# A change to a kernel

A Trainium2 kernel in raw Bass. Each change is traced through the code before it is run; then its result is given, and at the end why.

## The inputs

From the reference program:

~~~python
kernel_name = 'mk_decoder_postln_d1_seqx_r4_370b8a'
~~~

The reference program's inputs, by name, type and shape:

~~~text
x: float32 [2, 512, 1024]
ctx_4096: float32 [2, 1024, 1024]
L0_attn_w_q: float32 [1024, 4096]
L0_attn_w_k: float32 [1024, 1024]
L0_attn_w_v: float32 [1024, 1024]
L0_attn_w_o: float32 [4096, 1024]
L0_attn_w_lq: float32 [1024, 256]
L0_attn_w_lk: float32 [256, 4096]
L0_attn_w_lv: float32 [1024, 4096]
L0_attn_w_lo: float32 [4096, 1024]
L0_xattn_x1_scale: float32 [1]
L0_xattn_x1_zp: float32 [1]
L0_xattn_x2_scale: float32 [1]
L0_xattn_x2_zp: float32 [1]
L0_ffn_weight: float32 [1024, 1024]
~~~

## The kernel

This version passes the check below. Parts that the changes do not touch are left out, as marked.

~~~python
from contextlib import ExitStack
import numpy as np
import concourse.bass as bass
from concourse import mybir
ALU = mybir.AluOpType
ACT = mybir.ActivationFunctionType
F32 = mybir.dt.float32
F32R = mybir.dt.float32r
BF16 = mybir.dt.bfloat16
RMAX = bass.bass_isa.ReduceOp.max
P = 128
B, S, D = 2, 512, 1024
H, KVH, HD = 32, 8, 128
HG = H // KVH
LAT = 256
SC = 1024
FFN = 1024
KT = D // P
TT = S // P
N = 512
EPS = 1e-5
# ... lines 22 to 24 left out
QMIN, QMAX = 0.0, 255.0
ROUND = 1.5 * 2.0 ** 23
FP8_MAX, ABS_EPS = 448.0, 1e-12
# ... lines 28 to 31 left out
RAW, SPLIT = 4, 6
# ... lines 33 to 36 left out
UNITS = 8
# ... lines 38 to 40 left out
SPW = 1280
# ... lines 42 to 63 left out
def program(nc, wstream, xt, x, ctxt, wf, cos, sin, mask, ident, quant, out):
    ctx = ExitStack()
    with ctx:
# ... lines 67 to 123 stand in the diff
        v_raw = scratch[:, 2048:2560]
        x_raw = [scratch[:, 1024 * i:1024 * (i + 1)] for i in range(2)]
        BANK_A = [ctx.enter_context(nc.psum_tensor(f"bank_a{i}", [P, N], F32)) for i in range(4)]
        BANK_B = [ctx.enter_context(nc.psum_tensor(f"bank_b{i}", [P, N], F32)) for i in range(4)]
# ... lines 128 to 132 left out
        raw_in = [sem(f"raw_in{s}") for s in range(RAW)]
# ... lines 134 to 154 left out
        pT_ready = sem("pT_ready")
        pT_hi_done, pT_lo_done = sem("pT_hi_done"), sem("pT_lo_done")
# ... lines 157 to 178 stand in the diff
        w_max, x_max = sem("w_max"), sem("x_max")
        w_all, x_all = sem("w_all"), sem("x_all")
        wf_clipped, wf_hi_done, wf_lo_done = sem("wf_clipped"), sem("wf_hi_done"), sem("wf_lo_done")
# ... lines 182 to 184 left out
        y_done, y_out = sem("y_done"), sem("y_out")
        def wait(eng, s, value):
            if not isinstance(value, int) or value > 0:
                eng.wait_ge(s, value)
# ... lines 189 to 197 left out
        def _(sp):
            def load(b, g, c, pos, n):
                slot = RAW_SLOT[pos]
                if RAW_BACK[n]:
# ... lines 202 to 213 stand in the diff
            for table, src in ((cos_sb, cos), (sin_sb, sin), (mask_sb, mask), (ident_sb, ident)):
                sp.dma_start(table[:], src).then_inc(consts_in, 16)
            for b in range(B):
                if b == 0:
# ... lines 218 to 223 stand in the diff
                        sp.wait_ge(x1_out, 16 * TT * b)
                        load_acc(b)
# ... lines 226 to 254 stand in the diff
            def low(b, g, c, pos):
                pool.wait_ge(hi_done, chunk(b, g, c) + 1)
# ... lines 257 to 262 stand in the diff
                for c in range(CHUNKS):
                    low(b, 0, c, c)
                with pool.Fori(1, KVH) as g:
                    for c in range(CHUNKS):
# ... lines 267 to 280 stand in the diff
                r, s = RAW_SLOT[pos], SPLIT_SLOT[pos]
                steps = g - n[0]
                act.wait_ge(raw_in[r], 16 * (RAW_USE[n[1]] + steps * RAW_PER_GROUP[r]))
                if SPLIT_BACK[n[1]]:
                    act.wait_ge(chunk_used, chunk(b, g, c) - SPLIT_BACK[n[1]] + 1)
                nc.scalar.activation(w_hi[:, s], w_raw[:, r], ACT.Copy).then_inc(hi_done, 1)
# ... lines 287 to 311 left out
            def exponentials(G, u):
                for i, (_, _, at, w) in enumerate(TRI):
                    act.wait_ge(masked, 4 * (UNITS * G + u) + i + 1)
                    part = probs[:, u % 2, at:at + w]
                    nc.scalar.activation(part, part, ACT.Exp, bias=row_min[:, u % 2, i:i + 1], scale=-1.0,
                                         accum_out=row_sum[:, u % 2, i:i + 1]).then_inc(exped, 1)
            def pT_high(G, u):
                for i, (bank, at, w) in enumerate(PT_BANKS):
                    act.wait_ge(pT_ready, 3 * (UNITS * G + u) + i + 1)
                    nc.scalar.activation(pT_hi[:, at:at + w], BANK_B[bank][:, 0:w], ACT.Copy).then_inc(pT_hi_done, 1)
            def o_high(G, u):
                act.wait_ge(o_ready, UNITS * G + u + 1)
                nc.scalar.activation(o_hi[:, u], BANK_B[3][:], ACT.Copy).then_inc(o_hi_done, 1)
# ... lines 325 to 334 stand in the diff
                    high_ahead(b, g, c, tg)
                    if c == 1 and tg:
                        o_high(G - 1, UNITS - 1)
                    if 2 <= c < 6:
                        rotated_high(G, c - 2, lk_hi[:, c - 2])
                    if c == 6:
                        act.wait_ge(chunk_used, chunk(b, g, C_Q))
                        nc.scalar.activation(v_raw, BANK_B[1][:], ACT.Copy).then_inc(v_copied, 1)
                    if c == 7:
                        rotated_high(G, 4, k_hi[:])
                    if c == 9:
# ... lines 346 to 351 stand in the diff
                        rotated_high(G, c - 10, q_hi[:, c - 15])
                    if c == C_PREV:
                        for t in range(TT):
                            act.wait_ge(*bank_done(lv_ready, G, t, chunk(b, g, C_PREV)))
                            nc.scalar.activation(lv_hi[:, t], BANK_B[t][:], ACT.Copy).then_inc(lv_hi_done, 1)
# ... lines 357 to 367 left out
            for b in range(B):
# ... lines 369 to 374 left out
                for l in range(2):
                    act.wait_ge(*((chunk_used, chunk(b, 0, 0)) if l else (lq_ready, b + 1)))
                    nc.scalar.activation(lq_hi[:, l], BANK_A[l][:], ACT.Copy).then_inc(lq_hi_done, 1)
# ... lines 378 to 380 left out
                o_high(KVH * (b + 1) - 1, UNITS - 1)
                for c in range(C_TAIL):
                    high_ahead(b, KVH, c, KVH)
# ... lines 384 to 416 stand in the diff
                    nc.scalar.activation(x2T_hi[:, i, N * half:N * (half + 1)], BANK_B[2 * (i % 2) + half][:],
                                         ACT.Copy).then_inc(x2T_hi_done, 1)
            x2T_high(0)
            for i in range(NT):
# ... lines 421 to 424 left out
        def _(dve):
# ... lines 426 to 438 left out
            def mask_scores(G, u):
                for i, (_, bank, at, w) in enumerate(TRI):
                    col = at - N * bank
# ... lines 442 to 447 left out
            def normalise(G, u):
# ... lines 449 to 451 left out
                for i, (_, _, at, w) in enumerate(TRI):
                    part = probs[:, u % 2, at:at + w]
                    nc.vector.tensor_scalar(part, part, row_inv[:, u % 2, i:i + 1], None,
                                            ALU.mult).then_inc(normed, 1)
            def pT_low(G, u):
                for i, (bank, at, w) in enumerate(PT_BANKS):
                    dve.wait_ge(pT_hi_done, 3 * (UNITS * G + u) + i + 1)
                    nc.vector.tensor_tensor(pT_lo[:, at:at + w], BANK_B[bank][:, 0:w],
                                            pT_hi[:, at:at + w].bitcast(F32), ALU.subtract).then_inc(pT_lo_done, 1)
            def o_low(G, u):
                dve.wait_ge(o_hi_done, UNITS * G + u + 1)
                nc.vector.tensor_tensor(o_lo[:, u], BANK_B[3][:], o_hi[:, u].bitcast(F32),
                                        ALU.subtract).then_inc(o_lo_done, 1)
            def add_part(b, p, half, used, first):
                if first:
                    dve.wait_ge(acc_in, 16 * (b + 1))
                for t in range(TT):
                    dve.wait_ge(*bank_done(part_ready, p, t, used))
                    if not first:
# ... lines 471 to 476 stand in the diff
                    for half in range(2):
                        dve.wait_ge(added, 4 * (p + half) + t + 1)
                        nc.vector.bn_stats(stats[:, t, half], acc[:, t, N * half:N * (half + 1)]).then_inc(ln_stats, 1)
                    dve.wait_ge(ln_stats, 2 * (TT * b + t + 1))
                    nc.vector.bn_aggr(moments[:, t], stats[:, t].rearrange("p a n -> p (a n)")).then_inc(ln_moments, 1)
                for t in range(TT):
                    dve.wait_ge(ln_root, TT * b + t + 1)
                    nc.vector.reciprocal(spread[:, t:t + 1], spread[:, t:t + 1]).then_inc(ln_inv, 1)
                    dve.wait_ge(ln_inv, TT * b + t + 1)
                    nc.vector.tensor_scalar(acc[:, t], acc[:, t], moments[:, t, 0:1], spread[:, t:t + 1],
                                            ALU.subtract, ALU.mult).then_inc(ln_done, 1)
            def group(b, g, first):
# ... lines 489 to 493 left out
                for i in range(ROPES):
# ... lines 495 to 500 left out
                    if i == HG:
                        rotated_low(G, i, hi, lo)
                        dve.wait_ge(v_hi_done, G + 1)
# ... lines 504 to 512 stand in the diff
                                            ALU.subtract).then_inc(lv_lo_done, 1)
                mask_scores(G, 0)
                normalise(G, 0)
                mask_scores(G, 1)
                for u in range(UNITS):
# ... lines 518 to 523 left out
                        add_part(b, p + u // 2, u // 2 - 2, chunk(b, g, C_PREV + 4 + 2 * u), first)
                    if u + 1 < UNITS:
# ... lines 526 to 538 stand in the diff
                        x_low(0, quarter)
                for l in range(2):
                    dve.wait_ge(lq_hi_done, 2 * b + l + 1)
                    nc.vector.tensor_tensor(lq_lo[:, l], BANK_A[l][:], lq_hi[:, l].bitcast(F32),
# ... lines 543 to 548 stand in the diff
                o_low(KVH * (b + 1) - 1, UNITS - 1)
                p = 4 * KVH * (b + 1) - 2
                for half in range(2):
                    if b + 1 < B:
# ... lines 553 to 673 stand in the diff
                for half in range(2):
                    dve.wait_ge(x2T_hi_done, 2 * i + half + 1)
                    part = slice(N * half, N * (half + 1))
                    nc.vector.tensor_tensor(x2T_lo[:, i, part], BANK_B[2 * (i % 2) + half][:],
                                            x2T_hi[:, i, part].bitcast(F32), ALU.subtract).then_inc(x2T_lo_done, 1)
            dve.wait_ge(wf_lo_done, KT)
# ... lines 680 to 682 left out
            for i in range(NT):
                if i + 2 < NT:
                    clip_x2(i + 2)
                if i + 1 < NT:
# ... lines 687 to 693 stand in the diff
                moments_of(i, NT + i)
                layernorm(i, NT + i, y_done)
        @block.tensor
        def _(pe):
# ... lines 698 to 706 left out
            def scores(G, u):
# ... lines 708 to 714 left out
                for i, (qt, bank, at, w) in enumerate(TRI):
# ... lines 716 to 720 left out
                    col = at - N * bank
# ... lines 722 to 771 left out
            def group(b, g, first):
# ... lines 773 to 839 left out
                def own(i):
# ... lines 841 to 844 left out
                def part(i):
# ... lines 846 to 859 left out
            for b in range(B):
# ... lines 861 to 882 left out
                pe.wait_ge(o_lo_done, UNITS * KVH * (b + 1))
                for i in range(C_TAIL):
                    output(b, KVH, i, TAIL_POS + i, i, p, 4, lambda t: (added, 4 * (p - 1) + t + 1))
            def column_sums(b):
                for half in range(2):
# ... lines 888 to 894 stand in the diff
            def transpose_q1(i):
                pe.wait_ge(q1_done, i + 1)
                if i >= 2:
                    pe.wait_ge(q1T_done, i - 1)
                for k in range(KT):
                    last = nc.tensor.transpose(BANK_B[i % 2][:].bitcast(BF16)[:, P * k:P * (k + 1)],
                                               q1[:, i % 2, P * k:P * (k + 1)], ident_b[:])
                last.then_inc(q1T_ready, 1)
            def cross_product(i):
                pe.wait_ge(q1T_done, i + 1)
                for half in range(2):
                    if i >= 2:
                        pe.wait_ge(cross_read, 2 * (i - 2) + half + 1)
                    for k in range(KT):
                        last = nc.tensor.matmul(BANK_A[2 * (i % 2) + half][:], q1T[:, i % 2, P * k:P * (k + 1)],
                                                q2[:, KT * (i // TT) + k, N * half:N * (half + 1)],
                                                start=k == 0, stop=k == KT - 1)
                for k in range(KT):
                    last = nc.tensor.matmul(BANK_B[3][:, i:i + 1], q1T[:, i % 2, P * k:P * (k + 1)], ones[:, 0:1],
# ... lines 914 to 929 stand in the diff
                for half in range(2):
                    if i >= 2:
                        pe.wait_ge(x2T_lo_done, 2 * (i - 2) + half + 1)
# ... lines 933 to 939 stand in the diff
                if i + 1 < NT:
                    transpose_x2(i + 1)
                pe.wait_ge(x2T_lo_done, 2 * (i + 1))
                if i == 0:
                    pe.wait_ge(wf_lo_done, KT)
                for half in range(2):
                    if i >= 2:
                        pe.wait_ge(ffn_read, 2 * (i - 2) + half + 1)
                    part = slice(N * half, N * (half + 1))
# ... lines 949 to 954 left out
def kernel(x, ctx_4096, L0_attn_w_q, L0_attn_w_k, L0_attn_w_v, L0_attn_w_o, L0_attn_w_lq, L0_attn_w_lk,
# ... lines 956 to 979 left out
    freqs = np.outer(np.arange(S, dtype=np.float32), inv_freq).T
    cos = np.concatenate([np.cos(freqs)] * 2).astype(np.float32)
    sin = np.concatenate([np.sin(freqs), -np.sin(freqs)]).astype(np.float32)
    mask = np.zeros((P, S), np.float32)
# ... lines 984 to 992 stand in the diff
    args = {}
    for name, a in arrays.items():
        arrays[name] = np.ascontiguousarray(a)
        args[name] = nc.dram_tensor(name, a.shape, mybir.dt.from_np(a.dtype), kind="ExternalInput").ap()
# ... lines 997 to 1001 left out
~~~

## The check

Each version is built for the chip and then run in the instruction-level simulator with its race detector on. The run must end, and the outputs must be finite and agree with the reference within bounds. A version can fail by a data race, a semaphore race, a deadlock, NaN or inf, wrong values, a read of memory that it has not written, or a refusal by the build. The simulator fills memory that was never written with NaN and refuses most reads of bytes that still belong to an earlier tile.

## Change 1, to the kernel above

~~~diff
--- before.py
+++ after.py
@@ -67,57 +67,61 @@
         def sem(name):
             return ctx.enter_context(nc.semaphore(name))
         x1_dram = nc.dram_tensor("x1_scratch", (B, P, TT, D), F32, kind="Internal").ap()
+        q2_dram = nc.dram_tensor("q2_scratch", (2 * B * KT, P, N), BF16, kind="Internal").ap()
+        NT = B * TT
+        def sb(name, shape, dt, stack=ctx):
+            return stack.enter_context(nc.sbuf_tensor(name, shape, dt))
+        cos_sb, sin_sb, mask_sb = (sb(n, [P, S], F32) for n in ("cos_sb", "sin_sb", "mask_sb"))
+        ident_sb = sb("ident_sb", [P, P], F32)
+        ones, ident_b = sb("ones", [P, P], BF16), sb("ident_b", [P, P], BF16)
+        row_min, row_sum, row_inv = (sb(n, [P, 2, TT], F32) for n in ("row_min", "row_sum", "row_inv"))
+        stats = sb("stats", [P, NT, 2, 6], F32)
+        moments = sb("moments", [P, NT, 2], F32)
+        spread, shift = sb("spread", [P, NT], F32), sb("shift", [P, NT], F32)
+        row_abs = sb("row_abs", [P, NT], F32)
+        qv = sb("qv", [P, 4], F32)
+        sc = sb("sc", [P, 32], F32)
+        stage = sb("stage", [P, N], F32)
+        stage_q = sb("stage_q", [P, N], BF16)
         with ExitStack() as mem:
-            def sb(name, shape, dt):
-                return mem.enter_context(nc.sbuf_tensor(name, shape, dt))
-            xT_hi, xT_lo = (sb(n, [P, KT, S], F32R) for n in ("xT_hi", "xT_lo"))
-            acc = sb("acc", [P, TT, D], F32)
-            lq_hi, lq_lo = (sb(n, [P, 2, S], F32R) for n in ("lq_hi", "lq_lo"))
-            k_hi, k_lo = (sb(n, [P, S], F32R) for n in ("k_hi", "k_lo"))
-            v_hi, v_lo = (sb(n, [P, TT, HD], F32R) for n in ("v_hi", "v_lo"))
-            q_hi, q_lo = (sb(n, [P, HG, S], F32R) for n in ("q_hi", "q_lo"))
-            lk_hi, lk_lo = (sb(n, [P, HG, S], F32R) for n in ("lk_hi", "lk_lo"))
-            lv_hi, lv_lo = (sb(n, [P, TT, HG * HD], F32R) for n in ("lv_hi", "lv_lo"))
-            o_hi, o_lo = (sb(n, [P, UNITS, S], F32R) for n in ("o_hi", "o_lo"))
-            probs = sb("probs", [P, 2, SPW], F32)
-            pT_hi, pT_lo = (sb(n, [P, SPW], F32R) for n in ("pT_hi", "pT_lo"))
-            w_raw = sb("w_raw", [P, RAW, N], F32)
-            w_hi, w_lo = (sb(n, [P, SPLIT, N], F32R) for n in ("w_hi", "w_lo"))
-            cos_sb, sin_sb, mask_sb = (sb(n, [P, S], F32) for n in ("cos_sb", "sin_sb", "mask_sb"))
-            ident_sb = sb("ident_sb", [P, P], F32)
-            row_min, row_sum, row_inv = (sb(n, [P, 2, TT], F32) for n in ("row_min", "row_sum", "row_inv"))
-            stats = sb("stats", [P, TT, 2, 6], F32)
-            moments = sb("moments", [P, TT, 2], F32)
-            spread = sb("spread", [P, TT], F32)
-            eps_sb = sb("eps_sb", [P, 1], F32)
-        NT = B * TT
+            xT_hi, xT_lo = (sb(n, [P, KT, S], F32R, mem) for n in ("xT_hi", "xT_lo"))
+            lq_hi, lq_lo = (sb(n, [P, 2, S], F32R, mem) for n in ("lq_hi", "lq_lo"))
+            k_hi, k_lo = (sb(n, [P, S], F32R, mem) for n in ("k_hi", "k_lo"))
+            v_hi, v_lo = (sb(n, [P, TT, HD], F32R, mem) for n in ("v_hi", "v_lo"))
+            q_hi, q_lo = (sb(n, [P, HG, S], F32R, mem) for n in ("q_hi", "q_lo"))
+            lk_hi, lk_lo = (sb(n, [P, HG, S], F32R, mem) for n in ("lk_hi", "lk_lo"))
+            lv_hi, lv_lo = (sb(n, [P, TT, HG * HD], F32R, mem) for n in ("lv_hi", "lv_lo"))
+            probs = sb("probs", [P, 2, SPW], F32, mem)
+            pT_hi, pT_lo = (sb(n, [P, SPW], F32R, mem) for n in ("pT_hi", "pT_lo"))
+            acc = sb("acc", [P, TT, D], F32, mem)
+            o_hi, o_lo = (sb(n, [P, UNITS, S], F32R, mem) for n in ("o_hi", "o_lo"))
+            w_raw = sb("w_raw", [P, RAW, N], F32, mem)
+            w_hi, w_lo = (sb(n, [P, SPLIT, N], F32R, mem) for n in ("w_hi", "w_lo"))
+        AHEAD_OF_ACC = 2 * (KT * S + 2 * S + 2 * S + 3 * HG * S + SPW) + 2 * SPW
+        OF_ACC = TT * D
         with ExitStack() as mem:
-            def sb(name, shape, dt):
-                return mem.enter_context(nc.sbuf_tensor(name, shape, dt))
-            xs = sb("xs", [P, NT, D], F32)
-            wf_hi, wf_lo = (sb(n, [P, KT, FFN], F32R) for n in ("wf_hi", "wf_lo"))
-            qv = sb("qv", [P, 4], F32)
-            sc = sb("sc", [P, 32], F32)
-            ident_f = sb("ident_f", [P, P], F32)
-            stats2 = sb("stats2", [P, NT, 2, 6], F32)
-            moments2 = sb("moments2", [P, NT, 2], F32)
-            spread2 = sb("spread2", [P, NT], F32)
-            row_abs, w_abs = sb("row_abs", [P, NT], F32), sb("w_abs", [P, KT], F32)
-            with ExitStack() as own:
-                def sb1(name, shape, dt):
-                    return own.enter_context(nc.sbuf_tensor(name, shape, dt))
-                raw = sb1("raw", [P, KT, D], F32)
-                q2 = sb1("q2", [P, B * KT, D], BF16)
-                q1_f = sb1("q1_f", [P, 2, D], F32)
-                q1 = sb1("q1", [P, 2, D], BF16)
-                q1T = sb1("q1T", [P, 2, D], BF16)
-                cross = sb1("cross", [P, 2, D], F32)
-                corr = sb1("corr", [P, B, D], F32)
-                ones = sb1("ones", [P, P], BF16)
-                ident_b = sb1("ident_b", [P, P], BF16)
-            with ExitStack() as own:
-                x2T_hi, x2T_lo = (own.enter_context(nc.sbuf_tensor(n, [P, NT, D], F32R)) for n in ("x2T_hi", "x2T_lo"))
-                clipped = own.enter_context(nc.sbuf_tensor("clipped", [P, 2, D], F32))
+            xs = sb("xs", [P, TT, D], F32, mem)
+            wf_raw = sb("wf_raw", [P, KT, D], F32, mem)
+            q2 = sb("q2", [P, B * KT, D], BF16, mem)
+            q1_f = sb("q1_f", [P, D], F32, mem)
+            q1 = sb("q1", [P, 2, D], BF16, mem)
+            q1T = sb("q1T", [P, 2, D], BF16, mem)
+            cross = sb("cross", [P, 2, D], F32, mem)
+            x1_corr = sb("x1_corr", [P, 2, D], F32, mem)
+            corr = sb("corr", [P, B, D], F32, mem)
+        with ExitStack() as mem:
+            sb("ahead_of_wf", [P, AHEAD_OF_ACC + OF_ACC], F32, mem)
+            wf_hi, wf_lo = (sb(n, [P, KT, FFN], F32R, mem) for n in ("wf_hi", "wf_lo"))
+        with ExitStack() as mem:
+            sb("ahead_of_x2T", [P, TT * D], F32, mem)
+            x2T_hi, x2T_lo = (sb(n, [P, NT, D], F32R, mem) for n in ("x2T_hi", "x2T_lo"))
+            clipped = sb("clipped", [P, 2, D], F32, mem)
+        def tile(i):
+            return xs[:, i] if i < TT else acc[:, i - TT]
+        IS1, IS2, Z1, Z2, RZ1, RZ2, D1, D2, S12, KD, ND1, ND2, RS = range(13)
+        XS, WS, INV, C1, C2, C3, EPS_AT, W_PART, W_RUN, W_ALL, X_PART, X_ALL = range(13, 25)
+        def col(c):
+            return sc[:, c:c + 1]
         scratch = probs[:].rearrange("p a n -> p (a n)")
         rope_a = [scratch[:, 1024 * i:1024 * i + 512] for i in range(2)]
         rope_b = [scratch[:, 1024 * i + 512:1024 * i + 1024] for i in range(2)]
@@ -157,22 +161,30 @@
         o_ready, o_hi_done, o_lo_done = sem("o_ready"), sem("o_hi_done"), sem("o_lo_done")
         part_ready = sem("part_ready")
         added = sem("added")
-        eps_set = sem("eps_set")
         ln_stats, ln_moments = sem("ln_stats"), sem("ln_moments")
         ln_root, ln_inv, ln_done = sem("ln_root"), sem("ln_inv"), sem("ln_done")
         x1_out = sem("x1_out")
-        qv_in, ident_in = sem("qv_in"), sem("ident_in")
-        ctx_in = [sem(f"ctx_in{k}") for k in range(KT)]
-        xs_in = sem("xs_in")
+        qv_in = sem("qv_in")
+        stage_in = sem("stage_in")
+        affine = sem("affine")
+        piece_clipped = sem("piece_clipped")
+        q2_done = sem("q2_done")
+        q2_out = sem("q2_out")
+        w_part_done, w_run_done = sem("w_part_done"), sem("w_run_done")
+        q2_in = [sem(f"q2_in{n}") for n in range(B * KT)]
+        xs_in = [sem(f"xs_in{t}") for t in range(TT)]
+        wf_in = [sem(f"wf_in{k}") for k in range(KT)]
         scalars = sem("scalars")
         tables = sem("tables")
         dve_step = sem("dve_step")
-        affine = sem("affine")
-        q2_done = sem("q2_done")
+        q1_shifted = sem("q1_shifted")
         q1_done = sem("q1_done")
         q1T_ready, q1T_done = sem("q1T_ready"), sem("q1T_done")
         colsum_ready, corr_done = sem("colsum_ready"), sem("corr_done")
-        rowsum_ready = sem("rowsum_ready")
+        rowsum_ready, rowsum_read = sem("rowsum_ready"), sem("rowsum_read")
+        x1_corr_done = sem("x1_corr_done")
+        cross_summed = sem("cross_summed")
+        shifts_ready = sem("shifts_ready")
         cross_read = sem("cross_read")
         moments_ready, roots_ready = sem("moments_ready"), sem("roots_ready")
         x2_done = sem("x2_done")
@@ -202,12 +214,22 @@
                     sp.wait_ge(lo_done, chunk(b, g, c) - RAW_BACK[n] + 1)
                 row = chunk(0, g, c)
                 sp.dma_start(w_raw[:, slot], wstream[row]).then_inc(raw_in[slot], 16)
+            def pieces(G, c):
+                if c == 1:
+                    wait(sp, w_part_done, G)
+                    sp.dma_start(stage[:], ctxt[2 * G]).then_inc(stage_in, 16)
+                if c in (14, 26):
+                    j = (14, 26).index(c)
+                    sp.wait_ge(q2_done, 2 * G + j + 1)
+                    sp.dma_start(q2_dram[2 * G + j], stage_q[:]).then_inc(q2_out, 16)
+                    sp.dma_start(stage[:], wf[G] if j else ctxt[2 * G + 1]).then_inc(stage_in, 16)
             def load_acc(b):
                 sp.dma_start(acc[:].rearrange("p t n -> p (t n)"), x[b]).then_inc(acc_in, 16)
             def store_x1(b):
                 for t in range(TT):
                     sp.wait_ge(ln_done, TT * b + t + 1)
                     sp.dma_start(x1_dram[b, :, t], acc[:, t]).then_inc(x1_out, 16)
+            sp.dma_start(qv[:], quant).then_inc(qv_in, 16)
             for quarter in range(4):
                 load_x(sp, 0, quarter)
                 load(0, 0, quarter - C_LQ, LQ_POS + quarter, chunk(0, 0, quarter - C_LQ))
@@ -218,6 +240,7 @@
                     load_acc(0)
                 for c in range(CHUNKS):
                     load(b, 0, c, c, chunk(b, 0, c))
+                    pieces(KVH * b, c)
                     if b and c == 20:
                         store_x1(b - 1)
                     if b and c == 26:
@@ -226,29 +249,25 @@
                 with sp.Fori(1, KVH) as g:
                     for c in range(CHUNKS):
                         load(b, g, c, c, chunk(b, 1, c))
+                        pieces(g + KVH * b, c)
                 for c in range(C_TAIL):
                     load(b, KVH, c, TAIL_POS + c, chunk(b, KVH, c))
                 if b + 1 < B:
                     for c in range(C_LQ):
                         load(b + 1, 0, c - C_LQ, LQ_POS + c, chunk(b + 1, 0, c - C_LQ))
-            store_x1(B - 1)
-            sp.wait_ge(x1_out, 16 * TT * B)
-            sp.dma_start(qv[:], quant).then_inc(qv_in, 16)
-            sp.dma_start(ident_f[:], ident).then_inc(ident_in, 16)
+            sp.wait_ge(o_ready, UNITS * KVH * B)
+            sp.wait_ge(q2_out, 16 * 2 * KVH * B)
             for n in range(B * KT):
-                b, k = divmod(n, KT)
-                if b:
-                    sp.wait_ge(q2_done, n - KT + 1)
-                sp.dma_start(raw[:, k], ctxt[b, k]).then_inc(ctx_in[k], 16)
-                if n == 1:
-                    for i in range(B):
-                        sp.dma_start(xs[:, TT * i:TT * (i + 1)], x1_dram[i]).then_inc(xs_in, 16)
+                sp.dma_start(q2[:, n].rearrange("p (h n) -> p h n", h=2),
+                             q2_dram[2 * n:2 * n + 2].rearrange("h p n -> p h n")).then_inc(q2_in[n], 16)
+                if n < TT:
+                    sp.dma_start(xs[:, n], x1_dram[0, :, n]).then_inc(xs_in[n], 16)
             for k in range(KT):
-                sp.wait_ge(q2_done, KT + k + 1)
-                sp.dma_start(raw[:, k], wf[k]).then_inc(ctx_in[k], 16)
+                sp.dma_start(wf_raw[:, k].rearrange("p (h n) -> p h n", h=2),
+                             wf[2 * k:2 * k + 2].rearrange("h p n -> p h n")).then_inc(wf_in[k], 16)
             for i in range(NT):
                 sp.wait_ge(y_done, i + 1)
-                sp.dma_start(out[i // TT, i % TT], xs[:, i]).then_inc(y_out, 16)
+                sp.dma_start(out[i // TT, i % TT], tile(i)).then_inc(y_out, 16)
             sp.wait_ge(y_out, 16 * NT)
         @block.gpsimd
         def _(pool):
@@ -257,6 +276,10 @@
                 r, s = RAW_SLOT[pos], SPLIT_SLOT[pos]
                 nc.gpsimd.tensor_tensor(w_lo[:, s], w_raw[:, r], w_hi[:, s].bitcast(F32),
                                         ALU.subtract).then_inc(lo_done, 1)
+            def wf_low(k):
+                pool.wait_ge(wf_hi_done, k + 1)
+                nc.gpsimd.tensor_tensor(wf_lo[:, k], wf_raw[:, k], wf_hi[:, k].bitcast(F32),
+                                        ALU.subtract).then_inc(wf_lo_done, 1)
             for b in range(B):
                 for c in range(C_LQ):
                     low(b, 0, c - C_LQ, LQ_POS + c)
@@ -267,14 +290,22 @@
                         low(b, g, c, c)
                 for c in range(C_TAIL):
                     low(b, KVH, c, TAIL_POS + c)
-            pool.wait_ge(w_max, 1)
-            nc.gpsimd.partition_all_reduce(sc[:, 21:22], sc[:, 20:21], P, RMAX).then_inc(w_all, 1)
-            for k in range(KT):
-                pool.wait_ge(wf_hi_done, k + 1)
-                nc.gpsimd.tensor_tensor(wf_lo[:, k], raw[:, k], wf_hi[:, k].bitcast(F32),
-                                        ALU.subtract).then_inc(wf_lo_done, 1)
+            pool.wait_ge(w_run_done, KVH * B)
+            nc.gpsimd.partition_all_reduce(col(W_ALL), col(W_RUN), P, RMAX).then_inc(w_all, 1)
+            for i in range(NT):
+                if i < TT:
+                    pool.wait_ge(xs_in[i], 16)
+                else:
+                    pool.wait_ge(ln_done, NT - TT + i - TT + 1)
+                pool.wait_ge(corr_done, 2 * (i // TT) + 2)
+                if i >= 2:
+                    pool.wait_ge(cross_summed, i - 1)
+                nc.gpsimd.tensor_tensor(x1_corr[:, i % 2], tile(i), corr[:, i // TT], ALU.add).then_inc(x1_corr_done, 1)
+                if i >= 1:
+                    wf_low(i - 1)
+            wf_low(KT - 1)
             pool.wait_ge(x_max, 1)
-            nc.gpsimd.partition_all_reduce(sc[:, 23:24], sc[:, 22:23], P, RMAX).then_inc(x_all, 1)
+            nc.gpsimd.partition_all_reduce(col(X_ALL), col(X_PART), P, RMAX).then_inc(x_all, 1)
         @block.scalar
         def _(act):
             def high(b, g, c, pos, n):
@@ -325,10 +356,14 @@
             def roots_of_x1(b):
                 for t in range(TT):
                     act.wait_ge(ln_moments, TT * b + t + 1)
-                    if b == 0 and t == 0:
-                        act.wait_ge(eps_set, 1)
+                    act.wait_ge(scalars, 1)
                     nc.scalar.activation(spread[:, t:t + 1], moments[:, t, 1:2], ACT.Sqrt,
-                                         bias=eps_sb[:]).then_inc(ln_root, 1)
+                                         bias=col(EPS_AT)).then_inc(ln_root, 1)
+            def shift_piece(G, j):
+                act.wait_ge(stage_in, 16 * (3 * G + j + 1))
+                act.wait_ge(scalars, 1)
+                nc.scalar.activation(stage[:], stage[:], ACT.Identity, bias=qv[:, 3:4],
+                                     scale=col(IS2)).then_inc(affine, 1)
             def group(b, g, tg):
                 G = g + KVH * b
                 for c in range(CHUNKS):
@@ -346,6 +381,8 @@
                         act.wait_ge(vT_ready, G + 1)
                         nc.scalar.activation(v_hi[:].rearrange("p t n -> p (t n)"), BANK_B[2][:],
                                              ACT.Copy).then_inc(v_hi_done, 1)
+                    if c in (8, 19):
+                        shift_piece(G, (8, 19).index(c))
                     if c == 11 and b and not tg:
                         roots_of_x1(b - 1)
                     if 15 <= c < 19:
@@ -384,33 +421,53 @@
                     if b + 1 < B:
                         if c in (0, 2, 4, 6):
                             split_x(b + 1, c // 2)
-            roots_of_x1(B - 1)
-            def shift_context(n):
-                act.wait_ge(ctx_in[n % KT], 16 * (n // KT + 1))
-                if n == 0:
-                    act.wait_ge(scalars, 1)
-                nc.scalar.activation(raw[:, n % KT], raw[:, n % KT], ACT.Identity, bias=qv[:, 3:4],
-                                     scale=sc[:, 1:2]).then_inc(affine, 1)
+            def shift_x1(i):
+                if i < TT:
+                    act.wait_ge(xs_in[i], 16)
+                else:
+                    act.wait_ge(ln_done, NT - TT + i - TT + 1)
+                if i:
+                    act.wait_ge(q1_done, i)
+                nc.scalar.activation(q1_f[:], tile(i), ACT.Identity, bias=qv[:, 1:2],
+                                     scale=col(IS1)).then_inc(q1_shifted, 1)
             def copy_q1T(i):
                 act.wait_ge(q1T_ready, i + 1)
                 nc.scalar.activation(q1T[:, i % 2], BANK_B[i % 2][:].bitcast(BF16), ACT.Copy).then_inc(q1T_done, 1)
+            def scale_cross(i):
+                act.wait_ge(rowsum_ready, i + 1)
+                nc.scalar.activation(col(RS), BANK_B[3][:, i:i + 1], ACT.Copy, scale=col(C3)).then_inc(rowsum_read, 1)
+                act.wait_ge(rowsum_read, i + 1)
+                if i >= 2:
+                    act.wait_ge(cross_summed, i - 1)
+                for half in range(2):
+                    nc.scalar.activation(cross[:, i % 2, N * half:N * (half + 1)], BANK_A[2 * (i % 2) + half][:],
+                                         ACT.Identity, bias=col(RS), scale=col(S12)).then_inc(cross_read, 1)
             def root(i, n):
                 act.wait_ge(moments_ready, n + 1)
-                nc.scalar.activation(spread2[:, i:i + 1], moments2[:, i, 1:2], ACT.Sqrt,
-                                     bias=sc[:, 24:25]).then_inc(roots_ready, 1)
-            for n in range(KT):
-                shift_context(n)
+                nc.scalar.activation(spread[:, i:i + 1], moments[:, i, 1:2], ACT.Sqrt,
+                                     bias=col(EPS_AT)).then_inc(roots_ready, 1)
+            def apply_layernorm(i):
+                act.wait_ge(shifts_ready, i + 1)
+                nc.scalar.activation(tile(i), tile(i), ACT.Identity, bias=shift[:, i:i + 1],
+                                     scale=spread[:, i:i + 1]).then_inc(x2_done, 1)
+            def wf_high(k):
+                act.wait_ge(wf_clipped, k + 1)
+                nc.scalar.activation(wf_hi[:, k], wf_raw[:, k], ACT.Copy).then_inc(wf_hi_done, 1)
+            shift_x1(0)
+            shift_x1(1)
             copy_q1T(0)
+            roots_of_x1(B - 1)
             for i in range(NT):
-                if i < TT:
-                    shift_context(KT + 2 * i)
-                    shift_context(KT + 2 * i + 1)
                 if i + 1 < NT:
                     copy_q1T(i + 1)
+                scale_cross(i)
+                if i + 2 < NT:
+                    shift_x1(i + 2)
                 root(i, i)
-            for k in range(KT):
-                act.wait_ge(wf_clipped, k + 1)
-                nc.scalar.activation(wf_hi[:, k], raw[:, k], ACT.Copy).then_inc(wf_hi_done, 1)
+                if i:
+                    wf_high(i - 1)
+                apply_layernorm(i)
+            wf_high(KT - 1)
             def x2T_high(i):
                 for half in range(2):
                     act.wait_ge(x2T_ready, 2 * i + half + 1)
@@ -471,6 +528,21 @@
                         dve.wait_ge(added, 4 * (p - 2) + t + 1)
                     where = acc[:, t, N * half:N * (half + 1)]
                     nc.vector.tensor_tensor(where, BANK_A[t][:], where, ALU.add).then_inc(added, 1)
+            def quantise_piece(G, j):
+                n = 2 * G + j
+                dve.wait_ge(affine, n + 1)
+                nc.vector.tensor_scalar(stage[:], stage[:], QMIN, QMAX, ALU.max, ALU.min).then_inc(piece_clipped, 1)
+                dve.wait_ge(piece_clipped, n + 1)
+                wait(dve, q2_out, 16 * n)
+                nc.vector.tensor_scalar(stage_q[:], stage[:], ROUND, col(RZ2), ALU.add,
+                                        ALU.subtract).then_inc(q2_done, 1)
+            def largest_weight(G):
+                dve.wait_ge(stage_in, 16 * (3 * G + 3))
+                wait(dve, w_run_done, G)
+                nc.vector.tensor_reduce(col(W_PART), stage[:], mybir.AxisListType.X, ALU.max,
+                                        apply_absolute_value=True).then_inc(w_part_done, 1)
+                dve.wait_ge(w_part_done, G + 1)
+                nc.vector.tensor_tensor(col(W_RUN), col(W_RUN), col(W_PART), ALU.max).then_inc(w_run_done, 1)
             def layernorm_of_x1(b):
                 p = 4 * KVH * (b + 1) - 2
                 for t in range(TT):
@@ -504,9 +576,11 @@
                         nc.vector.tensor_tensor(v_lo[:].rearrange("p t n -> p (t n)"), BANK_B[2][:],
                                                 v_hi[:].bitcast(F32).rearrange("p t n -> p (t n)"),
                                                 ALU.subtract).then_inc(v_lo_done, 1)
+                        quantise_piece(G, 0)
                     if i == HG and first and b:
                         layernorm_of_x1(b - 1)
                 rotated_low(G, ROPES - 1, *tiles[-1][2:])
+                quantise_piece(G, 1)
                 for t in range(TT):
                     dve.wait_ge(lv_hi_done, TT * G + t + 1)
                     nc.vector.tensor_tensor(lv_lo[:, t], BANK_B[t][:], lv_hi[:, t].bitcast(F32),
@@ -526,13 +600,38 @@
                         o_low(G, u)
                     if u + 2 < UNITS:
                         mask_scores(G, u + 2)
+                    if u == 3:
+                        largest_weight(G)
             def x_low(b, quarter):
                 dve.wait_ge(x_hi_done, 4 * b + quarter + 1)
                 k = slice(2 * quarter, 2 * quarter + 2)
                 nc.vector.tensor_tensor(xT_lo[:, k].rearrange("p k n -> p (k n)"), x_raw[quarter % 2],
                                         xT_hi[:, k].bitcast(F32).rearrange("p k n -> p (k n)"),
                                         ALU.subtract).then_inc(x_lo_done, 1)
-            nc.vector.memset(eps_sb[:], EPS).then_inc(eps_set, 1)
+            steps = [0]
+            def link(ins):
+                steps[0] += 1
+                ins.then_inc(dve_step, 1)
+                dve.wait_ge(dve_step, steps[0])
+            s1, z1, s2, z2 = (qv[:, c:c + 1] for c in range(4))
+            dve.wait_ge(qv_in, 16)
+            link(nc.vector.memset(col(EPS_AT), EPS))
+            link(nc.vector.memset(col(W_RUN), 0.0))
+            link(nc.vector.reciprocal(col(IS1), s1))
+            link(nc.vector.reciprocal(col(IS2), s2))
+            for z, zc, rz, d, nd in ((z1, Z1, RZ1, D1, ND1), (z2, Z2, RZ2, D2, ND2)):
+                link(nc.vector.tensor_scalar(col(zc), z, QMIN, QMAX, ALU.max, ALU.min))
+                link(nc.vector.tensor_scalar(col(rz), col(zc), ROUND, None, ALU.add))
+                link(nc.vector.tensor_scalar(col(zc), col(rz), ROUND, None, ALU.subtract))
+                link(nc.vector.tensor_tensor(col(d), z, col(zc), ALU.subtract))
+                link(nc.vector.tensor_scalar(col(nd), col(d), -1.0, None, ALU.mult))
+            link(nc.vector.tensor_tensor(col(S12), s1, s2, ALU.mult))
+            link(nc.vector.tensor_tensor(col(KD), col(D1), col(D2), ALU.mult))
+            link(nc.vector.tensor_scalar(col(KD), col(KD), float(SC), None, ALU.mult))
+            link(nc.vector.tensor_tensor(col(C1), col(ND1), col(S12), ALU.mult))
+            link(nc.vector.tensor_tensor(col(C2), col(KD), col(S12), ALU.mult))
+            nc.vector.tensor_tensor(col(C3), col(ND2), col(S12), ALU.mult).then_inc(scalars, 1)
+            dve.wait_ge(scalars, 1)
             for b in range(B):
                 if b == 0:
                     for quarter in range(4):
@@ -543,6 +642,8 @@
                                             ALU.subtract).then_inc(lq_lo_done, 1)
                 if b == 0:
                     dve.wait_ge(consts_in, 64)
+                    link(nc.vector.memset(ones[:], 1.0))
+                    nc.vector.tensor_copy(ident_b[:], ident_sb[:]).then_inc(tables, 1)
                 group(b, 0, True)
                 with dve.Fori(1, KVH) as g:
                     group(b, g, False)
@@ -553,121 +654,76 @@
                         x_low(b + 1, 2 * half)
                         x_low(b + 1, 2 * half + 1)
                     add_part(b, p + half, half, chunk(b, KVH, 4 * half + 4), False)
-            layernorm_of_x1(B - 1)
-            steps = [0]
-            def link(ins):
-                steps[0] += 1
-                ins.then_inc(dve_step, 1)
-                dve.wait_ge(dve_step, steps[0])
-            def col(c):
-                return sc[:, c:c + 1]
-            s1, z1, s2, z2 = (qv[:, c:c + 1] for c in range(4))
-            IS1, IS2, Z1, Z2, RZ1, RZ2, D1, D2, S12, KD, ND1, ND2, RS = 0, 1, 2, 3, 4, 5, 6, 7, 8, 9, 10, 11, 12
-            XS, WS, INV = 13, 14, 15
-            dve.wait_ge(qv_in, 16)
-            dve.wait_ge(ident_in, 16)
-            link(nc.vector.memset(col(24), EPS))
-            link(nc.vector.memset(ones[:], 1.0))
-            nc.vector.tensor_copy(ident_b[:], ident_f[:]).then_inc(tables, 1)
-            link(nc.vector.reciprocal(col(IS1), s1))
-            link(nc.vector.reciprocal(col(IS2), s2))
-            for z, zc, rz, d, nd in ((z1, Z1, RZ1, D1, ND1), (z2, Z2, RZ2, D2, ND2)):
-                link(nc.vector.tensor_scalar(col(zc), z, QMIN, QMAX, ALU.max, ALU.min))
-                link(nc.vector.tensor_scalar(col(rz), col(zc), ROUND, None, ALU.add))
-                link(nc.vector.tensor_scalar(col(zc), col(rz), ROUND, None, ALU.subtract))
-                link(nc.vector.tensor_tensor(col(d), z, col(zc), ALU.subtract))
-                link(nc.vector.tensor_scalar(col(nd), col(d), -1.0, None, ALU.mult))
-            link(nc.vector.tensor_tensor(col(KD), col(D1), col(D2), ALU.mult))
-            link(nc.vector.tensor_scalar(col(KD), col(KD), float(SC), None, ALU.mult))
-            nc.vector.tensor_tensor(col(S12), s1, s2, ALU.mult).then_inc(scalars, 1)
-            dve.wait_ge(scalars, 1)
-            def quantise_context(n):
-                dve.wait_ge(affine, n + 1)
-                t = raw[:, n % KT]
-                link(nc.vector.tensor_scalar(t, t, QMIN, QMAX, ALU.max, ALU.min))
-                nc.vector.tensor_scalar(q2[:, n], t, ROUND, col(RZ2), ALU.add, ALU.subtract).then_inc(q2_done, 1)
             def quantise_x1(i):
-                if i == 0:
-                    dve.wait_ge(xs_in, 16 * B)
+                dve.wait_ge(q1_shifted, i + 1)
                 if i >= 2:
                     dve.wait_ge(q1T_ready, i - 1)
-                    dve.wait_ge(q1_done, i - 1)
-                t = q1_f[:, i % 2]
-                link(nc.vector.tensor_scalar(t, xs[:, i], col(IS1), z1, ALU.mult, ALU.add))
-                link(nc.vector.tensor_scalar(t, t, QMIN, QMAX, ALU.max, ALU.min))
-                nc.vector.tensor_scalar(q1[:, i % 2], t, ROUND, col(RZ1), ALU.add, ALU.subtract).then_inc(q1_done, 1)
+                link(nc.vector.tensor_scalar(q1_f[:], q1_f[:], QMIN, QMAX, ALU.max, ALU.min))
+                nc.vector.tensor_scalar(q1[:, i % 2], q1_f[:], ROUND, col(RZ1), ALU.add, ALU.subtract).then_inc(q1_done, 1)
             def correct(b):
                 for half in range(2):
                     dve.wait_ge(colsum_ready, 2 * b + half + 1)
-                    nc.vector.tensor_scalar(corr[:, b, N * half:N * (half + 1)], BANK_B[2][:], col(ND1), col(KD),
+                    nc.vector.tensor_scalar(corr[:, b, N * half:N * (half + 1)], BANK_B[2][:], col(C1), col(C2),
                                             ALU.mult, ALU.add).then_inc(corr_done, 1)
-                dve.wait_ge(corr_done, 2 * b + 2)
             def moments_of(i, n):
                 for half in range(2):
-                    link(nc.vector.bn_stats(stats2[:, i, half], xs[:, i, N * half:N * (half + 1)]))
-                nc.vector.bn_aggr(moments2[:, i], stats2[:, i].rearrange("p a n -> p (a n)")).then_inc(moments_ready, 1)
+                    link(nc.vector.bn_stats(stats[:, i, half], tile(i)[:, N * half:N * (half + 1)]))
+                nc.vector.bn_aggr(moments[:, i], stats[:, i].rearrange("p a n -> p (a n)")).then_inc(moments_ready, 1)
             def layernorm(i, n, done):
                 dve.wait_ge(roots_ready, n + 1)
-                link(nc.vector.reciprocal(spread2[:, i:i + 1], spread2[:, i:i + 1]))
-                nc.vector.tensor_scalar(xs[:, i], xs[:, i], moments2[:, i, 0:1], spread2[:, i:i + 1],
+                link(nc.vector.reciprocal(spread[:, i:i + 1], spread[:, i:i + 1]))
+                nc.vector.tensor_scalar(tile(i), tile(i), moments[:, i, 0:1], spread[:, i:i + 1],
                                         ALU.subtract, ALU.mult).then_inc(done, 1)
             def cross_residual(i):
-                dve.wait_ge(rowsum_ready, i + 1)
-                link(nc.vector.tensor_scalar(col(RS), BANK_B[3][:, i:i + 1], col(ND2), None, ALU.mult))
-                u = cross[:, i % 2]
-                for half in range(2):
-                    part = slice(N * half, N * (half + 1))
-                    nc.vector.scalar_tensor_tensor(out=u[:, part], in0=BANK_A[2 * (i % 2) + half][:], scalar=col(RS),
-                                                   in1=corr[:, i // TT, part], op0=ALU.add,
-                                                   op1=ALU.add).then_inc(cross_read, 1)
                 dve.wait_ge(cross_read, 2 * i + 2)
-                link(nc.vector.scalar_tensor_tensor(out=xs[:, i], in0=u, scalar=col(S12), in1=xs[:, i],
-                                                    op0=ALU.mult, op1=ALU.add))
+                dve.wait_ge(x1_corr_done, i + 1)
+                dve.wait_ge(q1_shifted, i + 1)
+                nc.vector.tensor_tensor(tile(i), cross[:, i % 2], x1_corr[:, i % 2], ALU.add).then_inc(cross_summed, 1)
+                dve.wait_ge(cross_summed, i + 1)
                 moments_of(i, i)
-            def finish_x2(i):
-                layernorm(i, i, x2_done)
+            def shift_of(i):
+                dve.wait_ge(roots_ready, i + 1)
+                link(nc.vector.reciprocal(spread[:, i:i + 1], spread[:, i:i + 1]))
+                nc.vector.tensor_scalar(shift[:, i:i + 1], moments[:, i, 0:1], spread[:, i:i + 1], -1.0,
+                                        ALU.mult, ALU.mult).then_inc(shifts_ready, 1)
+            def largest_x2(i):
                 dve.wait_ge(x2_done, i + 1)
-                link(nc.vector.tensor_reduce(row_abs[:, i:i + 1], xs[:, i], mybir.AxisListType.X, ALU.max,
+                link(nc.vector.tensor_reduce(row_abs[:, i:i + 1], tile(i), mybir.AxisListType.X, ALU.max,
                                              apply_absolute_value=True))
             def fp8_scale(c, biggest):
                 link(nc.vector.tensor_scalar(col(c), biggest, ABS_EPS, None, ALU.max))
                 link(nc.vector.reciprocal(col(c), col(c)))
                 link(nc.vector.tensor_scalar(col(c), col(c), FP8_MAX, None, ALU.mult))
+            def clip_weights(k):
+                dve.wait_ge(wf_in[k], 16)
+                link(nc.vector.tensor_scalar(wf_raw[:, k], wf_raw[:, k], col(WS), FP8_MAX, ALU.mult, ALU.min))
+                nc.vector.tensor_scalar(wf_raw[:, k], wf_raw[:, k], -FP8_MAX, None, ALU.max).then_inc(wf_clipped, 1)
             quantise_x1(0)
-            for n in range(KT):
-                quantise_context(n)
+            quantise_x1(1)
+            layernorm_of_x1(B - 1)
+            dve.wait_ge(w_all, 1)
+            fp8_scale(WS, col(W_ALL))
             correct(0)
-            quantise_x1(1)
             for i in range(NT):
                 cross_residual(i)
                 if i + 2 < NT:
                     quantise_x1(i + 2)
-                if i < TT:
-                    quantise_context(KT + 2 * i)
-                    quantise_context(KT + 2 * i + 1)
-                if i == TT - 1:
+                shift_of(i)
+                clip_weights(i)
+                if i:
+                    largest_x2(i - 1)
+                if i == TT - 2:
                     correct(1)
-                finish_x2(i)
-                if i >= TT:
-                    for k in (2 * (i - TT), 2 * (i - TT) + 1):
-                        dve.wait_ge(ctx_in[k], 16 * (B + 1))
-                        link(nc.vector.tensor_reduce(w_abs[:, k:k + 1], raw[:, k], mybir.AxisListType.X, ALU.max,
-                                                     apply_absolute_value=True))
-            nc.vector.tensor_reduce(col(20), w_abs[:], mybir.AxisListType.X, ALU.max).then_inc(w_max, 1)
-            nc.vector.tensor_reduce(col(22), row_abs[:], mybir.AxisListType.X, ALU.max).then_inc(x_max, 1)
-            dve.wait_ge(w_all, 1)
-            fp8_scale(WS, col(21))
-            for k in range(KT):
-                link(nc.vector.tensor_scalar(raw[:, k], raw[:, k], col(WS), FP8_MAX, ALU.mult, ALU.min))
-                nc.vector.tensor_scalar(raw[:, k], raw[:, k], -FP8_MAX, None, ALU.max).then_inc(wf_clipped, 1)
+            largest_x2(NT - 1)
+            nc.vector.tensor_reduce(col(X_PART), row_abs[:], mybir.AxisListType.X, ALU.max).then_inc(x_max, 1)
             dve.wait_ge(x_all, 1)
-            fp8_scale(XS, col(23))
+            fp8_scale(XS, col(X_ALL))
             link(nc.vector.tensor_tensor(col(INV), col(XS), col(WS), ALU.mult))
             link(nc.vector.reciprocal(col(INV), col(INV)))
             def clip_x2(i):
                 if i >= 2:
                     dve.wait_ge(x2T_ready, 2 * (i - 1))
-                link(nc.vector.tensor_scalar(clipped[:, i % 2], xs[:, i], col(XS), FP8_MAX, ALU.mult, ALU.min))
+                link(nc.vector.tensor_scalar(clipped[:, i % 2], tile(i), col(XS), FP8_MAX, ALU.mult, ALU.min))
                 nc.vector.tensor_scalar(clipped[:, i % 2], clipped[:, i % 2], -FP8_MAX, None,
                                         ALU.max).then_inc(x2_clipped, 1)
             def x2T_low(i):
@@ -687,7 +743,7 @@
                     x2T_low(i + 1)
                 for half in range(2):
                     dve.wait_ge(ffn_ready, 2 * i + half + 1)
-                    where = xs[:, i, N * half:N * (half + 1)]
+                    where = tile(i)[:, N * half:N * (half + 1)]
                     nc.vector.scalar_tensor_tensor(out=where, in0=BANK_A[2 * (i % 2) + half][:], scalar=col(INV),
                                                    in1=where, op0=ALU.mult, op1=ALU.add).then_inc(ffn_read, 1)
                 dve.wait_ge(ffn_read, 2 * i + 2)
@@ -888,7 +944,8 @@
                     if b or half:
                         pe.wait_ge(corr_done, 2 * b + half)
                     for k in range(KT):
-                        pe.wait_ge(q2_done, KT * b + k + 1)
+                        if not half:
+                            pe.wait_ge(q2_in[KT * b + k], 16)
                         last = nc.tensor.matmul(BANK_B[2][:], ones[:], q2[:, KT * b + k, N * half:N * (half + 1)],
                                                 start=k == 0, stop=k == KT - 1)
                     last.then_inc(colsum_ready, 1)
@@ -914,16 +971,16 @@
                                             start=k == 0, stop=k == KT - 1)
                 last.then_inc(rowsum_ready, 1)
             pe.wait_ge(tables, 1)
-            pe.wait_ge(scalars, 1)
+            pe.wait_ge(added, 4 * 4 * KVH * B)
+            transpose_q1(0)
             column_sums(0)
-            transpose_q1(0)
             for i in range(NT):
                 if i + 1 < NT:
                     transpose_q1(i + 1)
-                if i == TT:
+                if i == TT - 2:
                     column_sums(1)
                 if i:
-                    pe.wait_ge(cross_read, 2 * (i - 1) + 1)
+                    pe.wait_ge(rowsum_read, i)
                 cross_product(i)
             def transpose_x2(i):
                 pe.wait_ge(x2_clipped, i + 1)
@@ -933,7 +990,7 @@
                     for k in range(4):
                         last = nc.tensor.transpose(BANK_B[2 * (i % 2) + half][:, P * k:P * (k + 1)],
                                                    clipped[:, i % 2, P * (4 * half + k):P * (4 * half + k + 1)],
-                                                   ident_f[:])
+                                                   ident_sb[:])
                     last.then_inc(x2T_ready, 1)
             transpose_x2(0)
             for i in range(NT):
@@ -984,9 +1041,11 @@
     mask[:, S - P:] = np.where(np.tril(np.ones((P, P))) > 0, 0.0, MASKED)
     quant = np.concatenate([np.broadcast_to(np.asarray(a).reshape(1, 1), (P, 1)) for a in
                             (L0_xattn_x1_scale, L0_xattn_x1_zp, L0_xattn_x2_scale, L0_xattn_x2_zp)], axis=1)
+    def halves(w):
+        return np.asarray(w).reshape(-1, P, 2, N).transpose(0, 2, 1, 3).reshape(-1, P, N)
     arrays = {
         "wstream": np.stack(chunks), "xt": xt, "x": xr,
-        "ctx": np.asarray(ctx_4096).reshape(B, SC // P, P, D), "wf": np.asarray(L0_ffn_weight).reshape(KT, P, FFN),
+        "ctx": halves(ctx_4096), "wf": halves(L0_ffn_weight),
         "cos": cos, "sin": sin, "mask": mask, "ident": np.eye(P, dtype=np.float32), "quant": quant,
     }
     nc = bacc.Bacc("TRN2", target_bir_lowering=False, num_devices=1)
~~~

### Trace

1. Hunks in order, no judgement.
 - Allocation: `q2_dram`; persistent `sb` tables, `stage`, `stage_q`; four stacks overlaying one region; `tile(i)` gives `xs` or `acc`; `sc` columns are named.
 - Semaphores: `eps_set`, `ident_in`, `ctx_in` go; `stage_in`, `piece_clipped`, `q2_out`, `q2_in[16]`, `xs_in[4]`, `wf_in[8]`, `rowsum_read`, `cross_summed`, `x1_corr_done`, `shifts_ready` and others come.
 - SP: `pieces(G, c)` streams context and weight halves through `stage`; the tail loads `q2`, `xs`, `wf_raw`.
 - Pool: `w_all` from `W_RUN`, the `x1_corr` adds, `wf_low` interleaved.
 - ACT: `shift_piece`, `shift_x1`, `scale_cross`, `apply_layernorm`, `wf_high`.
 - DVE: `quantise_piece`, `largest_weight`, scalars moved first, tail loop rewritten; `correct(1)` moves from `i == TT - 1` to `i == TT - 2`.
 - PE: `column_sums` waits on `q2_in`; `column_sums(1)` moves from `i == TT` to `i == TT - 2`; the wait before `cross_product` becomes `rowsum_read`.
 - Host: `halves`, `ident_sb` for the transposes.

2. Does the space fit? Stack one, in fp32 words: xT 8192, lq 2048, k 1024, v 1024, q/lk/lv 12288, probs 2560, pT 2560 (sum 29696), acc to 33792, o to 41984, w_raw to 44032, w_hi/w_lo to 50176. That is 200704 B. Persistent: tables 6144, ident 512, ones and ident_b 512, row_* 96, stats 384, moments 64, spread/shift/row_abs 96, qv 16, sc 128, stage 2048, stage_q 1024, in all 11024 B. The total is 211728 B against 208 KiB = 212992 B, the usable size that the Trainium skill's SBUF page gives approximately. It fits by about 1,100 B before padding.

3. Do the overlays line up? `AHEAD_OF_ACC` = 2*(4096+1024+1024+6144+1280)+2560 = 29696, the offset of `acc`. Stack two: xs 4096, wf_raw to 12288, q2 to 20480, q1_f 21504, q1 22528, q1T 23552, cross 25600, x1_corr 27648, corr 29696. It ends exactly where `acc` starts. wf_hi/wf_lo run 33792 to 50176, over o and the w buffers. Live `acc` is untouched by these loads.

4. Does SP overwrite attention operands too early? `sp.wait_ge(o_ready, UNITS * KVH * B)` waits for the last unit's output on PE, and the skill's TensorE page says matmuls complete in program order. The remaining tail matmuls use o and w, above 33792. wf_hi is written only behind `wf_clipped`, which follows `correct(0)`, hence PE's `pe.wait_ge(added, 4 * 4 * KVH * B)` = 256, all 64 parts times 4 tiles. That order holds.

5. Is `stage` reused safely? G=0: c=1 loads, `stage_in` 16; ACT at c=8 waits 16; DVE clips, then `q2_done` 1. SP at c=14 waits 1, stores `stage_q`, loads again, `stage_in` 32. ACT at c=19 waits 32; DVE waits `q2_out` 16 before writing `stage_q`; `q2_done` 2. SP at c=26 waits 2, stores, loads wf[0], `stage_in` 48. `largest_weight(0)` waits 48. SP at c=1 of G=1 waits `w_part_done` 1. Only one load is in flight at a time, so the shared count is not ambiguous. G=15 ends at `stage_in` 768 and `q2_out` 512, matching the final SP wait.

6. Could these new waits stall the projections? The first piece needs ACT only to c=9 and SP to c=14; the second needs ACT to c=19 and SP to c=26. How far `high_ahead` runs is in left-out lines, so this is not settled completely; the printed distances do not show a cycle.

7. Tail start, first trips. ACT `shift_x1(0)`, then DVE `quantise_x1(0)` gives `q1_done` 1, which frees `shift_x1(1)` and PE `transpose_q1(0)`. `copy_q1T(0)` then lets ACT reach `roots_of_x1(1)`, which DVE's `layernorm_of_x1(1)` needs. PE enters `column_sums(0)`: half 0 raises `colsum_ready` to 1; half 1 waits `corr_done` 1. DVE reaches `correct(0)` after `w_all`, whose Pool wait `w_run_done` 16 is met. `corr_done` becomes 2. No hold-up here.

8. Trips i=0 and i=1. PE `cross_product(0)` raises `rowsum_ready` to 1; ACT writes RS with C3, raises `rowsum_read` to 1, then `cross_read` to 2. Pool's `x1_corr_done` 1 needs `corr_done` 2, present. DVE `cross_residual(0)`, `quantise_x1(2)`, `shift_of(0)`, `clip_weights(0)` follow. In trip 1 `cross_read` becomes 4, and `quantise_x1(3)` gives `q1_done` 4. RS is not rewritten under its readers: `root(i, i)` waits `moments_ready`, behind DVE's `cross_read` wait.

9. Trip i=2, with both moved calls. Can PE pass `column_sums(1)` before DVE answers it? PE at i=2 runs `transpose_q1(3)` (q1_done 4 is available), then `if i == TT - 2: column_sums(1)`, with TT = 4, and only afterwards `cross_product(2)`. In `column_sums(1)` half 0 waits `corr_done` 2 and raises `colsum_ready` to 3. Half 1 executes `pe.wait_ge(corr_done, 2 * b + half)` = 3. So far `corr_done` is 2.

10. Who raises `corr_done` to 3? Only `correct(1)` on DVE, called `if i == TT - 2`, that is in DVE's trip 2, after `cross_residual(2)`. That function opens with `dve.wait_ge(cross_read, 2 * i + 2)` = 6. `cross_read` 5 and 6 come from ACT's `scale_cross(2)`, which first waits `rowsum_ready` 3. `rowsum_ready` 3 is raised by the last matmul of `cross_product(2)`, which stands behind the blocked half 1 on PE.

11. Does anything break this circle? PE waits for DVE's `correct(1)`, DVE for ACT's `cross_read` 6, ACT for PE's `cross_product(2)`. No other printed line increments those three semaphores to these values. In the earlier version PE called at i = 4 and DVE answered at the end of i = 3, so DVE needed only `cross_product(3)`, already issued; the move took two trips off PE but one off DVE. No later instruction on these in-order streams can help, and no schedule avoids it.

12. Remaining places, briefly. `x2T` and `clipped` overlay wf_raw, q2, q1_f and q1; those writes come after the stuck trip. `col` is shadowed in `mask_scores` by a local that is not called. `halves` matches the `h p n` views. The 25 names fit 32 `sc` columns.

13. Weighing: the three-engine cycle at i = 2 is certain once the tail is reached, and nothing met before it showed a race, an unwritten read or an illegal operand. The remaining doubt lies in left-out lines. The expected result is that the run stops there with PE, DVE and ACT waiting on each other.

Verdict before the run: it deadlocks (chance of passing: 3 in 100).

### Result

The version deadlocked.

~~~text
DeadlockException: Deadlock detected!
simulate(): machine quiescent with 23 timeline(s) still parked — deadlock:
  core 0 I-10584: parked on SemWait { wait: SyncWait { sync_type: semaphore, id: 194, ant_name: Some("corr_done"), wait_mode: sem_ge_imm, wait_value: Some(3), wait_reg: None }, receive_overhead_ns: 29 }
  core 0 I-1086: parked on SemWait { wait: SyncWait { sync_type: semaphore, id: 217, ant_name: Some("y_done"), wait_mode: sem_ge_imm, wait_value: Some(1), wait_reg: None }, receive_overhead_ns: 0 }
  core 0 I-1641: parked on SemWait { wait: SyncWait { sync_type: semaphore, id: 209, ant_name: Some("wf_hi_done"), wait_mode: sem_ge_imm, wait_value: Some(2), wait_reg: None }, receive_overhead_ns: 35 }
[cut]
~~~

## Trying a fix

Steps 9 to 11 found this fault: `I-10584` parked on `corr_done` for 3 is PE's half 1 of `column_sums(1)`, called at `i == TT - 2`. The `wf_hi_done` 2 wait of `wf_low(1)` and SP's `y_done` 1 wait are followers. The message is cut. PE must call after `cross_product(2)`.

~~~diff
--- before.py
+++ after.py
@@ -978,5 +978,5 @@
                 if i + 1 < NT:
                     transpose_q1(i + 1)
-                if i == TT - 2:
+                if i == TT - 1:
                     column_sums(1)
                 if i:
~~~

PE now issues `cross_product(2)` first, so `cross_read` 6 lets DVE reach `correct(1)` in trip 2. `transpose_q1(4)` needs `q1_done` 5, raised earlier in that trip. The two halves alternate to `corr_done` 4, before Pool needs it at i = 4; `q2_in` is still waited before `cross_product(4)`. No space or count changes. The main risk is a race or wrong values in the later overlays that the deadlock hid. Chance of passing: 79 in 100.

The patched version passed the check.

The run confirms that the cycle is gone and shows no second fault behind it, overlays included; the patched version was not run on a chip. The patch cures the fault. It gives up one of the two trips by which the change moved `column_sums(1)` forward. Calling `correct(1)` before `cross_residual(2)` on DVE would keep PE's call at `TT - 2`: half 0 raises `colsum_ready` to 3 ahead of the blocked wait. So the sentence "PE must call after `cross_product(2)`" holds only while DVE's order stays as it is. No run shown tested that placement.

## Why change 1 failed

The rule comes from the code: each engine's waits stand in its own program order, so an answer must not stand behind a wait that needs work which the asking engine issues behind its own wait for that answer. Before the change, PE asked in trip 4, after `cross_product(3)`, the last product that DVE's trip 3 answer needed. The Trainium skill's page on debugging hangs names unsatisfiable semaphore waits as a cause, so a chip would hang too (not run).

The trace in hindsight. The verdict was right, and steps 9 and 10 decided it.

Step 11 has one slip: "DVE answered at the end of i = 3". The earlier code calls `correct(1)` in trip 3 before `finish_x2(i)`. The comparison it supports holds: PE moved from 4 to 2, DVE from 3 to 2.

Step 6 rested on left-out lines. The stop in the tail settles that the streamed pieces did not block the projections, and that the build accepted the space added up in step 2. The overlays that step 12 placed after the stuck trip were not reached in the failing run; the patched version ran through them and passed.

To carry over. When a call that hands data between engines is moved on any of them, list each engine's order from the request to the answer and check that the answering call stands before any wait that needs work which the asking engine issues behind its own wait for that answer.
